# TensorE warm-up matmuls, batch 0 value-projection schedule, and the order of the first normalisation

A Trainium2 kernel in raw Bass, reviewed for correctness before it was run.

## The reference

~~~python
import numpy as np
import jax
import jax.numpy as jnp
def _softmax(x, axis=-1):
    return jax.nn.softmax(x, axis=axis)
def _gelu(x):
    return jax.nn.gelu(x, approximate=True)
def _silu(x):
    return jax.nn.silu(x)
def _sigmoid(x):
    return jax.nn.sigmoid(x)
def _layernorm(x, axis=-1, eps=1e-05):
    m = jnp.mean(x, axis=axis, keepdims=True)
    v = jnp.var(x, axis=axis, keepdims=True)
    return (x - m) / jnp.sqrt(v + eps)
def _scatter_add(tgt, idx, src, axis=0):
    return tgt.at[idx].add(src)
def _segment_sum(src, seg, n):
    return jax.ops.segment_sum(src, seg, n)
kernel_name = 'mk_conv_seq_d1_conv_nchw256_r2_2ba782'
def setup_inputs(seed: int=0):
    np.random.seed(seed)
    _w = jnp.asarray
    def _rec_inputs():
        import jax
        import jax.numpy as jnp
        _gk = jax.random.key(seed)
        x = -0.0002928 + 1 * jax.random.normal(jax.random.fold_in(_gk, 1), (4, 128, 32, 32), jnp.float32)
        return x
    x = _rec_inputs()
    def _L0_conv_setup():
        import jax, jax.numpy as jnp
        import numpy as np
        GN_GROUPS = 8
        GN_EPS = 1e-05
        def _group_norm(x, w, b):
            B, C, H, W = x.shape
            g = x.reshape(B, GN_GROUPS, C // GN_GROUPS, H * W)
            mean = g.mean(axis=(2, 3), keepdims=True)
            var = g.var(axis=(2, 3), keepdims=True)
            g = (g - mean) * jax.lax.rsqrt(var + GN_EPS)
            h = g.reshape(B, C, H * W)
            return h * w[None, :, None] + b[None, :, None]
        key = jax.random.key(seed)
        ks = jax.random.split(key, 11)
        B, C, H, W = (4, 128, 32, 32)
        s = 1.0 / np.sqrt(C)
        inp = {'x': jax.random.normal(ks[0], (B, C, H, W), dtype=jnp.float32), 'gn_w': jnp.ones((C,), jnp.float32), 'gn_b': jnp.zeros((C,), jnp.float32), 'qw': jax.random.normal(ks[1], (C, C), jnp.float32) * s, 'qb': jnp.zeros((C,), jnp.float32), 'kw': jax.random.normal(ks[2], (C, C), jnp.float32) * s, 'kb': jnp.zeros((C,), jnp.float32), 'vw': jax.random.normal(ks[3], (C, C), jnp.float32) * s, 'vb': jnp.zeros((C,), jnp.float32), 'pw': jax.random.normal(ks[4], (C, C), jnp.float32) * s, 'pb': jnp.zeros((C,), jnp.float32)}
        return inp
    _L0_conv_all = _L0_conv_setup()
    _L0_conv_in = {k: v for k, v in _L0_conv_all.items() if k in ('gn_w', 'gn_b', 'qw', 'qb', 'kw', 'kb', 'vw', 'vb', 'pw', 'pb')}
    del _L0_conv_all
    return {'x': x, 'L0_conv_gn_w': _L0_conv_in['gn_w'], 'L0_conv_gn_b': _L0_conv_in['gn_b'], 'L0_conv_qw': _L0_conv_in['qw'], 'L0_conv_qb': _L0_conv_in['qb'], 'L0_conv_kw': _L0_conv_in['kw'], 'L0_conv_kb': _L0_conv_in['kb'], 'L0_conv_vw': _L0_conv_in['vw'], 'L0_conv_vb': _L0_conv_in['vb'], 'L0_conv_pw': _L0_conv_in['pw'], 'L0_conv_pb': _L0_conv_in['pb']}
def reference(x, L0_conv_gn_w, L0_conv_gn_b, L0_conv_qw, L0_conv_qb, L0_conv_kw, L0_conv_kb, L0_conv_vw, L0_conv_vb, L0_conv_pw, L0_conv_pb):
    import jax
    import jax.numpy as jnp
    def _L0_conv_ref(x, gn_w, gn_b, qw, qb, kw, kb, vw, vb, pw, pb):
        import jax, jax.numpy as jnp
        import numpy as np
        GN_GROUPS = 8
        GN_EPS = 1e-05
        def _group_norm(x, w, b):
            B, C, H, W = x.shape
            g = x.reshape(B, GN_GROUPS, C // GN_GROUPS, H * W)
            mean = g.mean(axis=(2, 3), keepdims=True)
            var = g.var(axis=(2, 3), keepdims=True)
            g = (g - mean) * jax.lax.rsqrt(var + GN_EPS)
            h = g.reshape(B, C, H * W)
            return h * w[None, :, None] + b[None, :, None]
        B, C, H, W = x.shape
        h = _group_norm(x, gn_w, gn_b)
        q = jnp.einsum('oc,bcn->bon', qw, h) + qb[None, :, None]
        k = jnp.einsum('oc,bcn->bon', kw, h) + kb[None, :, None]
        v = jnp.einsum('oc,bcn->bon', vw, h) + vb[None, :, None]
        attn = jnp.einsum('bcn,bcm->bnm', q, k) / jnp.sqrt(jnp.asarray(C, x.dtype))
        attn = jax.nn.softmax(attn, axis=-1)
        out = jnp.einsum('bnm,bcm->bcn', attn, v)
        out = jnp.einsum('oc,bcn->bon', pw, out) + pb[None, :, None]
        return x + out.reshape(B, C, H, W)
    def _gn(v, G=32, eps=1e-05):
        B_, C_, H_, W_ = v.shape
        g = v.reshape(B_, G, C_ // G, H_, W_)
        m = jnp.mean(g, axis=(2, 3, 4), keepdims=True)
        s = jnp.var(g, axis=(2, 3, 4), keepdims=True)
        return ((g - m) / jnp.sqrt(s + eps)).reshape(v.shape)
    def _ln_c(v, eps=1e-06):
        m = jnp.mean(v, axis=1, keepdims=True)
        s = jnp.var(v, axis=1, keepdims=True)
        return (v - m) / jnp.sqrt(s + eps)
    def _ln_t(v, eps=1e-05):
        m = jnp.mean(v, axis=-1, keepdims=True)
        s = jnp.var(v, axis=-1, keepdims=True)
        return (v - m) / jnp.sqrt(s + eps)
    def _to_tokens(v):
        B_, C_, H_, W_ = v.shape
        return v.reshape(B_, C_, H_ * W_).transpose(0, 2, 1)
    def _from_tokens(t, like):
        B_, C_, H_, W_ = like.shape
        return t.transpose(0, 2, 1).reshape(B_, C_, H_, W_)
    x = _L0_conv_ref(x, L0_conv_gn_w, L0_conv_gn_b, L0_conv_qw, L0_conv_qb, L0_conv_kw, L0_conv_kb, L0_conv_vw, L0_conv_vb, L0_conv_pw, L0_conv_pb)
    return x
_drawn_inputs = setup_inputs
def setup_inputs(seed=0):
    import zlib
    import numpy as np
    out = dict(_drawn_inputs(seed))
    spreads = {'L0_conv_gn_w': (1.0, 0.2),
     'L0_conv_gn_b': (0.0, 0.1),
     'L0_conv_qb': (0.0, 0.734),
     'L0_conv_kb': (0.0, 0.8),
     'L0_conv_vb': (0.0, 0.1),
     'L0_conv_pb': (0.0, 0.1)}
    factors = {}
    for name, (base, spread) in spreads.items():
        noise = np.random.default_rng([zlib.crc32(name.encode()), seed]).standard_normal(out[name].shape)
        drawn = base * np.exp(spread * noise) if base else spread * noise
        out[name] = jnp.asarray(drawn.astype(out[name].dtype))
    for name, factor in factors.items():
        out[name] = (out[name] * factor).astype(out[name].dtype)
    return out
~~~

## The kernel before

This version passed the check below.

~~~python
from contextlib import ExitStack
import concourse.bass as bass
from concourse import mybir
from concourse.alu_op_type import AluOpType as ALU
F32 = mybir.dt.float32
F32R = mybir.dt.float32r
ACT = mybir.ActivationFunctionType
AX = mybir.AxisListType
P = 128
Q = 32
NQ = P // Q
GROUPS = 8
EPS = 1e-5
BANK = 512
LAG = 12
AHEAD = 2
V_STEP = LAG - 9
RING = 3
TAIL_SPLIT = (1, 1, 2, 1, 1, 2)
TAIL_MULTIPLIED = (1, 2, 1, 2, 2)
def build(nc, x, vectors, weights, out):
    B, C, N = x.shape
    CH = N // P
    KT = CH
    CQ = CH * Q
    HALVES = N // BANK
    PT = KT // 2
    GC = BANK // P
    VP = 2
    VT = KT // VP
    SCALE = float(C) ** -0.5
    CPG = C // GROUPS
    STEPS = B * CH
    L = B - 1
    PAIRS = CH // 2
    PN = 2 * P
    DIRECT = CH * L
    assert B > 2 and B % 2 == 0 and C == P and HALVES == 2 and 2 * NQ == CH and 2 * CQ == BANK and CQ * PT == N
    with ExitStack() as ctx:
        def sb(name, shape, dt=F32):
            return ctx.enter_context(nc.sbuf_tensor(name, shape, dt))
        def psum(name, shape):
            return ctx.enter_context(nc.psum_tensor(name, shape, F32))
        def sem(name):
            return ctx.enter_context(nc.semaphore(name))
        x_sb = sb("x_sb", [P, B, N])
        w_in = sb("w_in", [P, 4, P])
        QW, KW, PW, VW = range(4)
        cols = sb("cols", [P, 6])
        GNW, GNB, QB, KB, VB, PB = range(6)
        qb_scaled = sb("qb_scaled", [P, 1])
        out_bias = sb("out_bias", [P, 1])
        ident = sb("ident", [P, P])
        group_mean = sb("group_mean", [P, P])
        minus_half = sb("minus_half", [P, 1])
        warm = sb("warm", [P, 1])
        wqk_hi = sb("wqk_hi", [P, 2, P], F32R)
        wqk_lo = sb("wqk_lo", [P, 2, P], F32R)
        wpv = sb("wpv", [P, P])
        bn = sb("bn", [P, HALVES, 6])
        chan = sb("chan", [P, 2])
        gmean = sb("gmean", [P, 1])
        dmean = sb("dmean", [P, 1])
        cvar = sb("cvar", [P, 1])
        gvar = sb("gvar", [P, 1])
        rstd = sb("rstd", [P, 1])
        gscale = sb("gscale", [P, 1])
        gms = sb("gms", [P, 1])
        gshift = sb("gshift", [P, 1])
        h = sb("h", [P, 2, N])
        h_hi = sb("h_hi", [P, N], F32R)
        h_lo = sb("h_lo", [P, N], F32R)
        qk_hi = sb("qk_hi", [P, 2, N], F32R)
        qk_lo = sb("qk_lo", [P, 2, N], F32R)
        v_hi = sb("v_hi", [P, 2, KT, P], F32R)
        v_lo = sb("v_lo", [P, 2, KT, P], F32R)
        negmax = sb("negmax", [P, CH])
        den = sb("den", [P, CH])
        rden = sb("rden", [P, 2, CH])
        probs = sb("probs", [P, 2, N])
        pT = sb("pT", [P, NQ, KT, CQ])
        p_hi = sb("p_hi", [P, RING, PT, CQ], F32R)
        p_lo = sb("p_lo", [P, RING, PT, CQ], F32R)
        rden_bc = sb("rden_bc", [P, N])
        normed = sb("normed", [P, 2, BANK])
        vL_hi, vL_lo = (v[:, :].rearrange("p (t c) -> p t c", t=KT) for v in (h_hi, h_lo))
        rdenL_bc = h[:, (L + 1) % 2, :]
        blocks = [sb("blocks0", [P, NQ, KT, CH, Q]), None]
        with nc.sbuf_tensor("blocks1", [P, NQ, KT, CH, Q], F32) as blocks1:
            blocks[1] = blocks1
        pair_hi = sb("pair_hi", [P, 2, KT, 2, P], F32R)
        pair_lo = sb("pair_lo", [P, 2, KT, 2, P], F32R)
        S = psum("S", [P, 2, N])
        ACC = psum("ACC", [P, NQ, CQ])
        BC = psum("BC", [P, BANK])
        VT_PS = psum("VT_PS", [P, BANK])
        pair_out = [VT_PS[:, 0:PN], VT_PS[:, PN:2 * PN], VT_PS[:, 0:PN], ACC[:, 0, :]]
        x0_loaded = [sem(f"x0_loaded{f}") for f in range(HALVES)]
        xs_loaded, w_loaded, cols_loaded = map(sem, ("xs_loaded", "w_loaded", "cols_loaded"))
        ident_ready, gm_ready, half_ready = map(sem, ("ident_ready", "gm_ready", "half_ready"))
        qbs_ready, wqk_hi_ready, wqk_lo_ready = map(sem, ("qbs_ready", "wqk_hi_ready", "wqk_lo_ready"))
        pv_psum, wpv_ready, bias_ready = map(sem, ("pv_psum", "wpv_ready", "bias_ready"))
        bn_ready, chan_ready, gmean_psum, gmean_ready = map(sem, ("bn_ready", "chan_ready", "gmean_psum", "gmean_ready"))
        dmean_ready, cvar_ready, gvar_psum, gvar_ready = map(sem, ("dmean_ready", "cvar_ready", "gvar_psum", "gvar_ready"))
        rstd_ready, gscale_ready, gms_ready, gshift_ready = map(sem, ("rstd_ready", "gscale_ready", "gms_ready", "gshift_ready"))
        h_ready, h_hi_ready, h_lo_ready = map(sem, ("h_ready", "h_hi_ready", "h_lo_ready"))
        resid_ready = sem("resid_ready")
        k_psum, k_hi_ready, k_lo_ready = map(sem, ("k_psum", "k_hi_ready", "k_lo_ready"))
        q_psum, q_hi_ready, q_lo_ready = map(sem, ("q_psum", "q_hi_ready", "q_lo_ready"))
        v_psum, v_hi_ready, v_lo_ready = map(sem, ("v_psum", "v_hi_ready", "v_lo_ready"))
        scores_psum, negmax_ready, probs_ready, blocks_ready = map(sem, ("scores_psum", "negmax_ready", "probs_ready", "blocks_ready"))
        moved = [sem(f"moved{a}") for a in range(NQ)]
        MOVED = 16 * NQ
        p_hi_ready, p_lo_ready, part_done = map(sem, ("p_hi_ready", "p_lo_ready", "part_done"))
        rden_ready, bc_psum, bc_ready = map(sem, ("rden_ready", "bc_psum", "bc_ready"))
        pT_psum, pair_hi_ready, pair_lo_ready, pair_done = map(sem, ("pT_psum", "pair_hi_ready", "pair_lo_ready", "pair_done"))
        pair_normed, pair_out_ready = map(sem, ("pair_normed", "pair_out_ready"))
        normed_ready, out_ready, stored = map(sem, ("normed_ready", "out_ready", "stored"))
        def parts_of(c, lag, tail):
            t = c - CH * (L - 1) - lag
            if t < 0:
                return range(max(c - lag, 0), max(c - lag + 1, 0))
            first = CH * (L - 1) + sum(tail[:t])
            return range(first, first + sum(tail[t:t + 1]))
        def parts_split(c):
            return parts_of(c, LAG - AHEAD, TAIL_SPLIT)
        def parts_multiplied(c):
            return parts_of(c, LAG, TAIL_MULTIPLIED)
        block = ctx.enter_context(nc.Block())
        @block.sync
        def _(sp):
            for f in range(HALVES):
                cs = slice(BANK * f, BANK * (f + 1))
                sp.dma_start(x_sb[:, 0, cs], x[0, :, cs]).then_inc(x0_loaded[f], 16)
            sp.dma_start(cols[:, :], vectors).then_inc(cols_loaded, 16)
            sp.dma_start(w_in[:, :, :], weights.rearrange("n a b -> a n b")).then_inc(w_loaded, 16)
            sp.dma_start(x_sb[:, 1:B, :], x[1:B].rearrange("b c n -> c b n")).then_inc(xs_loaded, 16)
            for b in range(B):
                if b < L:
                    sp.wait_ge(blocks_ready, CH * (b + 1))
                    for a in range(NQ):
                        if b > 0:
                            sp.wait_ge(p_hi_ready, CH * (b - 1) + 2 * (a + 1))
                            sp.wait_ge(p_lo_ready, CH * (b - 1) + 2 * (a + 1))
                        for j in range(NQ):
                            sp.dma_start(pT[Q * j:Q * (j + 1), a].rearrange("p t n -> p (t n)"),
                                         blocks[b % 2][Q * a:Q * (a + 1), j].rearrange("p t c q -> p (t c q)"))\
                              .then_inc(moved[a], 16)
                if 0 < b < L:
                    sp.wait_ge(out_ready, 2 * b)
                    sp.dma_start(out[b - 1], x_sb[:, b - 1, :]).then_inc(stored, 16)
            sp.wait_ge(pair_out_ready, 2)
            sp.dma_start(out[L, :, 0:BANK], x_sb[:, L, 0:BANK]).then_inc(stored, 16)
            sp.wait_ge(out_ready, 2 * L)
            sp.dma_start(out[L - 1], x_sb[:, L - 1, :]).then_inc(stored, 16)
            for r in range(PAIRS // 2, PAIRS):
                sp.wait_ge(pair_out_ready, r + 1)
                cs = slice(PN * r, PN * (r + 1))
                sp.dma_start(out[L, :, cs], x_sb[:, L, cs]).then_inc(stored, 16)
            sp.wait_ge(stored, 16 * (B + PAIRS // 2))
        @block.tensor
        def _(pe):
            def group_means(b):
                pe.wait_ge(chan_ready, b + 1)
                pe.matmul(BC[:, 0:1], group_mean[:, :], chan[:, 0:1], start=True, stop=True).then_inc(gmean_psum, 1)
            def group_vars(b):
                pe.wait_ge(cvar_ready, b + 1)
                pe.matmul(BC[:, 2:3], group_mean[:, :], cvar[:, :], start=True, stop=True).then_inc(gvar_psum, 1)
            def project_k(b):
                if b > 0:
                    pe.wait_ge(probs_ready, CH * b - 1)
                for f in range(HALVES):
                    pe.wait_ge(h_hi_ready, HALVES * b + f + 1)
                    pe.wait_ge(h_lo_ready, HALVES * b + f + 1)
                    cs = slice(BANK * f, BANK * (f + 1))
                    pe.matmul(S[:, 0, cs], wqk_hi[:, 1, :], h_hi[:, cs], start=True, stop=False)
                    pe.matmul(S[:, 0, cs], wqk_lo[:, 1, :], h_hi[:, cs], start=False, stop=False)
                    pe.matmul(S[:, 0, cs], wqk_hi[:, 1, :], h_lo[:, cs], start=False, stop=True).then_inc(k_psum, 1)
            def project_q(b):
                if b > 0:
                    pe.wait_ge(probs_ready, CH * b)
                for f in range(HALVES):
                    cs = slice(BANK * f, BANK * (f + 1))
                    pe.matmul(S[:, 1, cs], wqk_lo[:, 0, :], h_hi[:, cs], start=True, stop=False)
                    pe.matmul(S[:, 1, cs], wqk_hi[:, 0, :], h_hi[:, cs], start=False, stop=False)
                    pe.matmul(S[:, 1, cs], wqk_hi[:, 0, :], h_lo[:, cs], start=False, stop=True).then_inc(q_psum, 1)
            def scores(c):
                b, i = c // CH, c % CH
                if i == 0:
                    pe.wait_ge(k_hi_ready, HALVES * (b + 1))
                    pe.wait_ge(k_lo_ready, HALVES * (b + 1))
                    pe.wait_ge(q_hi_ready, 2 * b + 1)
                    pe.wait_ge(q_lo_ready, 2 * b + 1)
                if i == 1:
                    pe.wait_ge(q_hi_ready, 2 * (b + 1))
                    pe.wait_ge(q_lo_ready, 2 * (b + 1))
                if c >= 2:
                    pe.wait_ge(probs_ready, c - 1)
                if c >= DIRECT + 2:
                    pe.wait_ge(pair_hi_ready, 2 * (c - 1 - DIRECT))
                    pe.wait_ge(pair_lo_ready, 2 * (c - 1 - DIRECT))
                qs = slice(P * i, P * (i + 1))
                for f in range(HALVES):
                    ks = slice(BANK * f, BANK * (f + 1))
                    pe.matmul(S[:, c % 2, ks], qk_hi[:, 0, qs], qk_hi[:, 1, ks], start=True, stop=False)
                    pe.matmul(S[:, c % 2, ks], qk_hi[:, 0, qs], qk_lo[:, 1, ks], start=False, stop=False)
                for f in range(HALVES):
                    ks = slice(BANK * f, BANK * (f + 1))
                    last = pe.matmul(S[:, c % 2, ks], qk_lo[:, 0, qs], qk_hi[:, 1, ks], start=False, stop=True)
                last.then_inc(scores_psum, 1)
            def value_part(m):
                b, n = m // CH, m % CH
                a, half = n // 2, n % 2
                if n == 0:
                    pe.wait_ge(v_hi_ready, VP * (b + 1))
                    pe.wait_ge(v_lo_ready, VP * (b + 1))
                if n % 4 == 0 and b > 0:
                    pe.wait_ge(normed_ready, 2 * (b - 1) + n // 4 + 1)
                pe.wait_ge(p_hi_ready, m + 1)
                pe.wait_ge(p_lo_ready, m + 1)
                for u in range(PT):
                    t = PT * half + u
                    pe.matmul(ACC[:, a, :], v_hi[:, b % 2, t, :], p_hi[:, m % RING, u, :], start=(t == 0), stop=False)
                    pe.matmul(ACC[:, a, :], v_hi[:, b % 2, t, :], p_lo[:, m % RING, u, :], start=False, stop=False)
                    last = pe.matmul(ACC[:, a, :], v_lo[:, b % 2, t, :], p_hi[:, m % RING, u, :],
                                     start=False, stop=(t == KT - 1))
                last.then_inc(part_done, 1)
            def broadcast_rden(k):
                b, g = k // 2, k % 2
                pe.wait_ge(rden_ready, k + 1)
                if k > 0:
                    pe.wait_ge(bc_ready, k)
                pe.wait_ge(gvar_ready, min(b + 3, B))
                for c in range(GC):
                    col = rden[:, b % 2, GC * g + c:GC * g + c + 1]
                    last = pe.transpose(BC[:, P * c:P * (c + 1)], col.to_broadcast([P, P]), ident[:, :])
                last.then_inc(bc_psum, 1)
            def transpose_probs(c):
                pe.wait_ge(probs_ready, c + 1)
                for t in range(KT):
                    last = pe.transpose(S[:, c % 2, P * t:P * (t + 1)], probs[:, c % 2, P * t:P * (t + 1)], ident[:, :])
                    if t % (KT // 2) == KT // 2 - 1:
                        last.then_inc(pT_psum, 1)
            def value_pair(r, half):
                if half == 0:
                    pe.wait_ge(v_hi_ready, VP * B)
                    pe.wait_ge(v_lo_ready, VP * B)
                    pe.wait_ge(pair_hi_ready, 4 * (r + 1))
                    pe.wait_ge(pair_lo_ready, 4 * (r + 1))
                    if r == 2:
                        pe.wait_ge(pair_normed, 2)
                    if r == 3:
                        pe.wait_ge(normed_ready, 2 * L - 1)
                for t in range(PT * half, PT * (half + 1)):
                    hi, lo = (p[:, r % 2, t].rearrange("p d q -> p (d q)") for p in (pair_hi, pair_lo))
                    pe.matmul(pair_out[r], vL_hi[:, t, :], hi, start=(t == 0), stop=False)
                    pe.matmul(pair_out[r], vL_hi[:, t, :], lo, start=False, stop=False)
                    last = pe.matmul(pair_out[r], vL_lo[:, t, :], hi, start=False, stop=(t == KT - 1))
                if half == 1:
                    last.then_inc(pair_done, 1)
            def value_tiles(b, p):
                if b + p > 0:
                    pe.wait_ge(v_hi_ready, VP * b + p)
                    pe.wait_ge(v_lo_ready, VP * b + p)
                for u in range(VT):
                    t = VT * p + u
                    last = pe.matmul(VT_PS[:, P * u:P * (u + 1)], h[:, b % 2, P * t:P * (t + 1)], wpv[:, :],
                                     start=True, stop=True)
                last.then_inc(v_psum, 1)
            pe.wait_ge(gm_ready, 3)
            group_means(0)
            group_vars(0)
            pe.wait_ge(w_loaded, 16)
            pe.wait_ge(gvar_ready, 1)
            pe.matmul(BC[:, 0:P], w_in[:, VW, :], w_in[:, PW, :], start=True, stop=True)
            pe.wait_ge(cols_loaded, 16)
            pe.matmul(BC[:, P:P + 1], w_in[:, PW, :], cols[:, VB:VB + 1], start=True, stop=True).then_inc(pv_psum, 1)
            pe.wait_ge(wqk_hi_ready, 2)
            pe.wait_ge(wqk_lo_ready, 2)
            project_k(0)
            project_q(0)
            pe.wait_ge(ident_ready, 1)
            for c in range(STEPS + 2):
                b, i = c // CH, c % CH
                if i == 0 and b < B:
                    for m in parts_multiplied(c):
                        value_part(m)
                if c < STEPS:
                    scores(c)
                if c == DIRECT + GC + 2:
                    broadcast_rden(2 * L)
                if c == STEPS:
                    broadcast_rden(2 * L + 1)
                if i != 0 or b == B:
                    for m in parts_multiplied(c)[:1]:
                        value_part(m)
                if c > DIRECT and c <= STEPS:
                    transpose_probs(c - 1)
                if i != 0 or b == B:
                    for m in parts_multiplied(c)[1:]:
                        value_part(m)
                if c >= DIRECT + 3:
                    value_pair((c - DIRECT - 3) // 2, (c - DIRECT - 3) % 2)
                if b < L and i == CH - 1:
                    project_k(b + 1)
                    project_q(b + 1)
                if 0 < b < B and i in (GC, GC + 1):
                    broadcast_rden(2 * (b - 1) + i - GC)
                if b < L and i == 2:
                    if b == 0:
                        pe.wait_ge(bias_ready, 1)
                        pe.wait_ge(wpv_ready, 1)
                    if b > 1:
                        pe.wait_ge(bc_ready, 2 * (b - 1))
                    group_means(b + 1)
                if b < L and i == 3:
                    group_vars(b + 1)
                if b < L and 0 <= i - V_STEP < VP:
                    if b == 0:
                        pe.wait_ge(wpv_ready, 1)
                    value_tiles(b, i - V_STEP)
                if b == L and i < VP:
                    value_tiles(L, i)
            value_pair(PAIRS - 1, 1)
        @block.scalar
        def _(act):
            def normalize_hi(b, f0, f1):
                act.wait_ge(gshift_ready, b + 1)
                if b > 0:
                    act.wait_ge(q_psum, HALVES * b)
                cs = slice(BANK * f0, BANK * f1)
                act.activation(h_hi[:, cs], x_sb[:, b, cs], ACT.Identity, bias=gshift[:, :], scale=gscale[:, :])\
                   .then_inc(h_hi_ready, f1 - f0)
            def add_k_bias(b):
                if b > 0:
                    act.wait_ge(scores_psum, CH * b)
                for f in range(HALVES):
                    act.wait_ge(k_psum, HALVES * b + f + 1)
                    cs = slice(BANK * f, BANK * (f + 1))
                    act.activation(qk_hi[:, 1, cs], S[:, 0, cs], ACT.Identity, bias=cols[:, KB:KB + 1])\
                       .then_inc(k_hi_ready, 1)
            def add_q_bias(b):
                for f in range(HALVES):
                    act.wait_ge(q_psum, 2 * b + f + 1)
                    cs = slice(BANK * f, BANK * (f + 1))
                    act.activation(qk_hi[:, 0, cs], S[:, 1, cs], ACT.Identity, bias=qb_scaled[:, :]).then_inc(q_hi_ready, 1)
            def exponentials(c):
                i = c % CH
                act.wait_ge(negmax_ready, c + 1)
                if c >= DIRECT + 2:
                    act.wait_ge(pT_psum, 2 * (c - 1 - DIRECT))
                elif c >= 2:
                    act.wait_ge(blocks_ready, c - 1)
                if c >= CH and i % GC == 0:
                    act.wait_ge(rden_ready, 2 * (c // CH - 1) + i // GC + 1)
                act.activation(probs[:, c % 2, :], S[:, c % 2, :], ACT.Exp, bias=negmax[:, i:i + 1],
                               accum_out=den[:, i:i + 1]).then_inc(probs_ready, 1)
            def split_probs(m):
                b, n = m // CH, m % CH
                a, half = n // 2, n % 2
                if half == 0:
                    act.wait_ge(moved[a], MOVED * (b + 1))
                if m >= RING:
                    act.wait_ge(part_done, m - RING + 1)
                    act.wait_ge(p_lo_ready, m - RING + 1)
                act.copy(p_hi[:, m % RING], pT[:, a, PT * half:PT * (half + 1), :]).then_inc(p_hi_ready, 1)
            def split_v(b, p):
                act.wait_ge(v_psum, VP * b + p + 1)
                if b == L:
                    act.copy(vL_hi[:, VT * p:VT * (p + 1), :],
                             VT_PS[:, :].rearrange("p (t c) -> p t c", t=VT)).then_inc(v_hi_ready, 1)
                    return
                if b > 1:
                    act.wait_ge(part_done, CH * (b - 1) - 1 + p)
                act.copy(v_hi[:, b % 2, VT * p:VT * (p + 1), :],
                         VT_PS[:, 0:VT * P].rearrange("p (t c) -> p t c", t=VT)).then_inc(v_hi_ready, 1)
            def split_pairs(c):
                r, d = (c - DIRECT) // 2, c % 2
                for f in range(2):
                    act.wait_ge(pT_psum, 2 * (c - DIRECT) + f + 1)
                    if c == DIRECT and f == 0:
                        for a in range(NQ):
                            act.wait_ge(moved[a], MOVED * (L - 1))
                    if r > 1:
                        act.wait_ge(pair_done, r - 1)
                        act.wait_ge(pair_lo_ready, 4 * (r - 1))
                    ts = slice(PT * f, PT * (f + 1))
                    act.copy(pair_hi[:, r % 2, ts, d, :], S[:, c % 2, BANK * f:BANK * (f + 1)]
                             .rearrange("p (t q) -> p t q", t=PT)).then_inc(pair_hi_ready, 1)
            act.wait_ge(half_ready, 1)
            act.activation(warm[:, :], minus_half[:, :], ACT.Exp)
            act.wait_ge(w_loaded, 16)
            act.mul(wqk_hi[:, 0, :], w_in[:, QW, :], SCALE).then_inc(wqk_hi_ready, 1)
            act.copy(wqk_hi[:, 1, :], w_in[:, KW, :]).then_inc(wqk_hi_ready, 1)
            for f in range(HALVES):
                normalize_hi(0, f, f + 1)
            act.wait_ge(qbs_ready, 1)
            add_k_bias(0)
            add_q_bias(0)
            for c in range(STEPS + 1):
                b, i = c // CH, c % CH
                if 0 < b < B and i == 0:
                    add_k_bias(b)
                    add_q_bias(b)
                if c > DIRECT:
                    split_pairs(c - 1)
                ahead = parts_split(c)
                for m in ahead[:1]:
                    split_probs(m)
                if c < STEPS:
                    exponentials(c)
                for m in ahead[1:]:
                    split_probs(m)
                if b < B and i == 1:
                    act.wait_ge(bias_ready, 1)
                    act.wait_ge(h_ready, HALVES * (b + 1))
                    act.wait_ge(h_hi_ready, HALVES * (b + 1))
                    act.activation(x_sb[:, b, :], x_sb[:, b, :], ACT.Identity, bias=out_bias[:, :])\
                       .then_inc(resid_ready, 1)
                if b < L and 0 <= i - V_STEP < VP:
                    split_v(b, i - V_STEP)
                if b == L and i < VP:
                    split_v(b, i)
                if 0 < b < B and i in (GC, GC + 1):
                    g = i - GC
                    act.wait_ge(bc_psum, 2 * (b - 1) + g + 1)
                    if b > 1:
                        act.wait_ge(normed_ready, 2 * (b - 1))
                    act.copy(rden_bc[:, BANK * g:BANK * (g + 1)], BC[:, :]).then_inc(bc_ready, 1)
                if c == DIRECT + GC + 2 or c == STEPS:
                    g = (c - DIRECT) // CH
                    act.wait_ge(bc_psum, 2 * L + g + 1)
                    act.wait_ge(v_psum, VP * L)
                    act.copy(rdenL_bc[:, BANK * g:BANK * (g + 1)], BC[:, :]).then_inc(bc_ready, 1)
                if b < L and i == CH - 3:
                    normalize_hi(b + 1, 0, HALVES)
        @block.vector
        def _(dve):
            def channel_stats(b, f):
                if b > 0:
                    dve.wait_ge(chan_ready, b)
                dve.bn_stats(bn[:, f, :], x_sb[:, b, BANK * f:BANK * (f + 1)]).then_inc(bn_ready, 1)
            def channel_means(b):
                dve.wait_ge(bn_ready, HALVES * (b + 1))
                if b > 0:
                    dve.wait_ge(gmean_psum, b)
                    dve.wait_ge(cvar_ready, b)
                dve.bn_aggr(chan[:, :], bn[:, :, :].rearrange("p a b -> p (a b)")).then_inc(chan_ready, 1)
            def channel_vars(b):
                dve.wait_ge(gmean_psum, b + 1)
                if b > 0:
                    dve.wait_ge(gms_ready, b)
                dve.tensor_copy(gmean[:, :], BC[:, 0:1]).then_inc(gmean_ready, 1)
                dve.wait_ge(gmean_ready, b + 1)
                dve.tensor_tensor(dmean[:, :], chan[:, 0:1], gmean[:, :], ALU.subtract).then_inc(dmean_ready, 1)
                dve.wait_ge(dmean_ready, b + 1)
                dve.scalar_tensor_tensor(cvar[:, :], dmean[:, :], dmean[:, 0:1], chan[:, 1:2], ALU.mult, ALU.add)\
                   .then_inc(cvar_ready, 1)
            def group_var(b):
                dve.wait_ge(gvar_psum, b + 1)
                dve.tensor_scalar(gvar[:, :], BC[:, 2:3], EPS, None, ALU.add).then_inc(gvar_ready, 1)
            def shift(b):
                dve.wait_ge(gscale_ready, b + 1)
                dve.tensor_tensor(gms[:, :], gmean[:, :], gscale[:, :], ALU.mult).then_inc(gms_ready, 1)
                dve.wait_ge(gms_ready, b + 1)
                dve.tensor_tensor(gshift[:, :], cols[:, GNB:GNB + 1], gms[:, :], ALU.subtract).then_inc(gshift_ready, 1)
            def normalize(b, f0, f1):
                dve.wait_ge(gshift_ready, b + 1)
                if b > 0:
                    dve.wait_ge(v_psum, VP * b)
                cs = slice(BANK * f0, BANK * f1)
                dve.tensor_scalar(h[:, b % 2, cs], x_sb[:, b, cs], gscale[:, :], gshift[:, :], ALU.mult, ALU.add)\
                   .then_inc(h_ready, f1 - f0)
            def split_k(b):
                for f in range(HALVES):
                    dve.wait_ge(k_hi_ready, HALVES * b + f + 1)
                    cs = slice(BANK * f, BANK * (f + 1))
                    dve.scalar_tensor_tensor(qk_lo[:, 1, cs], S[:, 0, cs], cols[:, KB:KB + 1], qk_hi[:, 1, cs].bitcast(F32),
                                             ALU.add, ALU.subtract).then_inc(k_lo_ready, 1)
            def split_q(b):
                for f in range(HALVES):
                    dve.wait_ge(q_hi_ready, 2 * b + f + 1)
                    cs = slice(BANK * f, BANK * (f + 1))
                    dve.scalar_tensor_tensor(qk_lo[:, 0, cs], S[:, 1, cs], qb_scaled[:, :], qk_hi[:, 0, cs].bitcast(F32),
                                             ALU.add, ALU.subtract).then_inc(q_lo_ready, 1)
            def row_max(c):
                i = c % CH
                dve.wait_ge(scores_psum, c + 1)
                dve.tensor_reduce(negmax[:, i:i + 1], S[:, c % 2, :], AX.X, ALU.max, negate=True)\
                   .then_inc(negmax_ready, 1)
            def transpose_blocks(c):
                b, i = c // CH, c % CH
                dve.wait_ge(probs_ready, c + 1)
                if i == 0 and b > 1:
                    for a in range(NQ):
                        dve.wait_ge(moved[a], MOVED * (b - 1))
                dve.transpose(blocks[b % 2][:, :, :, i, :].rearrange("p j t q -> p t j q"),
                              probs[:, c % 2, :].rearrange("p (t j q) -> p t j q", t=KT, j=NQ)).then_inc(blocks_ready, 1)
            def invert_denominators(c):
                b, i = c // CH, c % CH
                if i % GC == GC - 1:
                    g = i // GC
                    if b > 1:
                        dve.wait_ge(bc_psum, 2 * (b - 2) + g + 1)
                    dve.wait_ge(probs_ready, c + 1)
                    dve.reciprocal(rden[:, b % 2, GC * g:GC * (g + 1)], den[:, GC * g:GC * (g + 1)])\
                       .then_inc(rden_ready, 1)
            def divide(b, half):
                dve.wait_ge(part_done, CH * b + 4 * (half + 1))
                dve.wait_ge(bc_ready, 2 * (b + 1))
                if b > 0:
                    dve.wait_ge(out_ready, 2 * (b - 1) + half + 1)
                a = slice(2 * half, 2 * half + 2)
                dve.tensor_tensor(normed[:, half, :].rearrange("p (c a q) -> p c a q", c=CH, a=2),
                                  ACC[:, a, :].rearrange("p a (c q) -> p c a q", c=CH),
                                  rden_bc[:, :].rearrange("p (c a q) -> p c a q", c=CH, a=NQ)[:, :, a, :], ALU.mult)\
                   .then_inc(normed_ready, 1)
            def split_v(b, p):
                dve.wait_ge(v_hi_ready, VP * b + p + 1)
                ts = slice(VT * p, VT * (p + 1))
                hi, lo = (vL_hi, vL_lo) if b == L else (v_hi[:, b % 2], v_lo[:, b % 2])
                dve.tensor_tensor(lo[:, ts, :], VT_PS[:, :].rearrange("p (t c) -> p t c", t=VT),
                                  hi[:, ts, :].bitcast(F32), ALU.subtract).then_inc(v_lo_ready, 1)
            def split_pairs(c):
                r, d = (c - DIRECT) // 2, c % 2
                for f in range(2):
                    dve.wait_ge(pair_hi_ready, 2 * (c - DIRECT) + f + 1)
                    if r > 1:
                        dve.wait_ge(pair_done, r - 1)
                    ts = slice(PT * f, PT * (f + 1))
                    dve.tensor_tensor(pair_lo[:, r % 2, ts, d, :], S[:, c % 2, BANK * f:BANK * (f + 1)]
                                      .rearrange("p (t q) -> p t q", t=PT),
                                      pair_hi[:, r % 2, ts, d, :].bitcast(F32), ALU.subtract).then_inc(pair_lo_ready, 1)
            def finish_pair(r):
                dve.wait_ge(bc_ready, 2 * L + r // 2 + 1)
                dve.wait_ge(pair_done, max(r + 1, 2))
                cs = slice(PN * r, PN * (r + 1))
                dve.tensor_tensor(rdenL_bc[:, cs], pair_out[r], rdenL_bc[:, cs], ALU.mult).then_inc(pair_normed, 1)
                dve.wait_ge(pair_normed, r + 1)
                dve.wait_ge(resid_ready, B)
                dve.tensor_tensor(x_sb[:, L, cs], rdenL_bc[:, cs], x_sb[:, L, cs], ALU.add).then_inc(pair_out_ready, 1)
            dve.memset(minus_half[:, :], -0.5).then_inc(half_ready, 1)
            for f in range(HALVES):
                dve.wait_ge(x0_loaded[f], 16)
                channel_stats(0, f)
            channel_means(0)
            dve.wait_ge(cols_loaded, 16)
            dve.tensor_scalar(qb_scaled[:, :], cols[:, QB:QB + 1], SCALE, None, ALU.mult).then_inc(qbs_ready, 1)
            channel_vars(0)
            group_var(0)
            for w, scale in ((QW, SCALE), (KW, 1.0)):
                dve.wait_ge(wqk_hi_ready, w + 1)
                dve.scalar_tensor_tensor(wqk_lo[:, w, :], w_in[:, w, :], scale, wqk_hi[:, w, :].bitcast(F32),
                                         ALU.mult, ALU.subtract).then_inc(wqk_lo_ready, 1)
            shift(0)
            for f in range(HALVES):
                normalize(0, f, f + 1)
                dve.wait_ge(h_ready, f + 1)
                dve.wait_ge(h_hi_ready, f + 1)
                cs = slice(BANK * f, BANK * (f + 1))
                dve.tensor_tensor(h_lo[:, cs], h[:, 0, cs], h_hi[:, cs].bitcast(F32), ALU.subtract).then_inc(h_lo_ready, 1)
            dve.wait_ge(pv_psum, 1)
            dve.tensor_copy(wpv[:, :], BC[:, 0:P]).then_inc(wpv_ready, 1)
            dve.tensor_tensor(out_bias[:, :], BC[:, P:P + 1], cols[:, PB:PB + 1], ALU.add).then_inc(bias_ready, 1)
            split_k(0)
            split_q(0)
            for c in range(STEPS + 1):
                b, i = c // CH, c % CH
                if 0 < b < B and i == 0:
                    split_k(b)
                    split_q(b)
                    transpose_blocks(c - 1)
                    invert_denominators(c - 1)
                if b < L and i == 3:
                    channel_vars(b + 1)
                if c == DIRECT + 7:
                    finish_pair(0)
                    finish_pair(1)
                if c < STEPS:
                    row_max(c)
                if 0 < c <= DIRECT and i > 0:
                    transpose_blocks(c - 1)
                    invert_denominators(c - 1)
                if c > DIRECT:
                    invert_denominators(c - 1)
                    split_pairs(c - 1)
                if b < L and i == 3:
                    group_var(b + 1)
                if b < L and i == 4:
                    shift(b + 1)
                    normalize(b + 1, 0, HALVES)
                if LAG + 4 <= c < STEPS and (c - LAG) % 4 == 0:
                    m = c - LAG - 4
                    divide(m // CH, m % CH // 4)
                if b < L and i < HALVES:
                    if c == 0:
                        dve.wait_ge(xs_loaded, 16)
                    channel_stats(b + 1, i)
                if b < L and i == 1:
                    channel_means(b + 1)
                if b < L and 0 <= i - V_STEP < VP:
                    split_v(b, i - V_STEP)
                if b == L and i < VP:
                    split_v(b, i)
                if c == DIRECT + 7:
                    divide(L - 1, 0)
            divide(L - 1, 1)
            finish_pair(2)
            finish_pair(3)
        @block.gpsimd
        def _(pool):
            def group_scale(b):
                pool.wait_ge(gvar_ready, b + 1)
                if b > 0:
                    pool.wait_ge(h_ready, HALVES * b)
                    pool.wait_ge(h_hi_ready, HALVES * b)
                pool.tensor_tensor(rstd[:, :], gvar[:, :], minus_half[:, :], ALU.pow).then_inc(rstd_ready, 1)
                pool.wait_ge(rstd_ready, b + 1)
                pool.tensor_tensor(gscale[:, :], rstd[:, :], cols[:, GNW:GNW + 1], ALU.mult).then_inc(gscale_ready, 1)
            def split_h(b):
                pool.wait_ge(h_ready, HALVES * (b + 1))
                pool.wait_ge(h_hi_ready, HALVES * (b + 1))
                pool.wait_ge(q_psum, HALVES * b)
                pool.tensor_tensor(h_lo[:, :], h[:, b % 2, :], h_hi[:, :].bitcast(F32), ALU.subtract)\
                    .then_inc(h_lo_ready, HALVES)
            def split_probs(m):
                n = m % CH
                a, half = n // 2, n % 2
                pool.wait_ge(p_hi_ready, m + 1)
                pool.tensor_tensor(p_lo[:, m % RING], pT[:, a, PT * half:PT * (half + 1), :],
                                   p_hi[:, m % RING].bitcast(F32), ALU.subtract).then_inc(p_lo_ready, 1)
            def add_residual(b, half):
                pool.wait_ge(normed_ready, 2 * b + half + 1)
                pool.wait_ge(resid_ready, b + 1)
                xs = x_sb[:, b, :].rearrange("p (c h r) -> p c h r", c=CH, h=2)[:, :, half, :]
                pool.tensor_tensor(xs, normed[:, half, :].rearrange("p (c r) -> p c r", c=CH), xs, ALU.add)\
                    .then_inc(out_ready, 1)
            pool.memset(ident[:, :], 0.0).then_inc(gm_ready, 1)
            pool.wait_ge(gm_ready, 1)
            pool.affine_select(out=ident[:, :], in_=ident[:, :], compare_op=ALU.not_equal, fill=1.0, base=0,
                               pattern=[[-1, P]], channel_multiplier=1).then_inc(ident_ready, 1)
            gm = group_mean[:, :].rearrange("p (g c) -> p g c", g=GROUPS)
            pool.memset(group_mean[:, :], 1.0 / CPG).then_inc(gm_ready, 1)
            pool.wait_ge(gm_ready, 2)
            pool.affine_select(out=gm, in_=gm, compare_op=ALU.is_ge, fill=0.0, base=0,
                               pattern=[[-CPG, GROUPS], [0, CPG]], channel_multiplier=1).then_inc(ident_ready, 1)
            pool.wait_ge(ident_ready, 2)
            pool.affine_select(out=gm, in_=gm, compare_op=ALU.is_ge, fill=0.0, base=CPG - 1,
                               pattern=[[CPG, GROUPS], [0, CPG]], channel_multiplier=-1).then_inc(gm_ready, 1)
            pool.wait_ge(half_ready, 1)
            pool.wait_ge(cols_loaded, 16)
            group_scale(0)
            for c in range(STEPS + 1):
                b, i = c // CH, c % CH
                for m in parts_split(c):
                    split_probs(m)
                if b < L and i == 3:
                    group_scale(b + 1)
                if b < L and i == CH - 3:
                    split_h(b + 1)
                if c >= LAG + 4 and (c - LAG) % 4 == 0 and c < STEPS:
                    m = c - LAG - 4
                    add_residual(m // CH, m % CH // 4)
                if c == DIRECT + 7:
                    add_residual(L - 1, 0)
            add_residual(L - 1, 1)
def kernel(x, L0_conv_gn_w, L0_conv_gn_b, L0_conv_qw, L0_conv_qb, L0_conv_kw, L0_conv_kb,
           L0_conv_vw, L0_conv_vb, L0_conv_pw, L0_conv_pb):
    import numpy as np
    import concourse.bacc as bacc
    from concourse.bass_utils import run_bass_kernel_spmd
    B, C, H, W = x.shape
    given = {
        "x": np.asarray(x).reshape(B, C, H * W),
        "vectors": np.stack([L0_conv_gn_w, L0_conv_gn_b, L0_conv_qb, L0_conv_kb, L0_conv_vb, L0_conv_pb], axis=1),
        "weights": np.stack([np.transpose(L0_conv_qw), np.transpose(L0_conv_kw), np.transpose(L0_conv_pw), L0_conv_vw]),
    }
    arrays = {name: np.ascontiguousarray(a) for name, a in given.items()}
    nc = bacc.Bacc("TRN2", target_bir_lowering=False, num_devices=1)
    ins = {n: nc.dram_tensor(n, a.shape, mybir.dt.from_np(a.dtype), kind="ExternalInput").ap()
           for n, a in arrays.items()}
    out = nc.dram_tensor("out", arrays["x"].shape, F32, kind="ExternalOutput").ap()
    build(nc, **ins, out=out)
    got = run_bass_kernel_spmd(nc, [arrays], core_ids=[0])
    return got.results[0]["out"].reshape(B, C, H, W)
~~~

## The change

The change aims to shorten the start of the kernel. TensorE runs throwaway identity matmuls into the idle `VT_PS` bank while inputs and weights arrive, so that its clock gate has opened before the first projections. Batch 0's value tiles and their hi/lo split move from steps 3 and 4 to steps 5 and 6 through `v_step(b)`, because nothing multiplies by them until step 12. VectorE also normalises both halves of batch 0 before it computes either `h_lo` half, so it does not stall between them on ScalarE.

~~~diff
--- before.py
+++ after.py
@@ -14,8 +14,9 @@
 BANK = 512
 LAG = 12
 AHEAD = 2
 V_STEP = LAG - 9
+WARM_UP = (12, 14)
 RING = 3
 TAIL_SPLIT = (1, 1, 2, 1, 1, 2)
 TAIL_MULTIPLIED = (1, 2, 1, 2, 2)
 def build(nc, x, vectors, weights, out):
@@ -115,8 +116,10 @@
         rden_ready, bc_psum, bc_ready = map(sem, ("rden_ready", "bc_psum", "bc_ready"))
         pT_psum, pair_hi_ready, pair_lo_ready, pair_done = map(sem, ("pT_psum", "pair_hi_ready", "pair_lo_ready", "pair_done"))
         pair_normed, pair_out_ready = map(sem, ("pair_normed", "pair_out_ready"))
         normed_ready, out_ready, stored = map(sem, ("normed_ready", "out_ready", "stored"))
+        def v_step(b):
+            return CH - VP - 1 if b == 0 else V_STEP
         def parts_of(c, lag, tail):
             t = c - CH * (L - 1) - lag
             if t < 0:
                 return range(max(c - lag, 0), max(c - lag + 1, 0))
@@ -266,16 +269,22 @@
                     t = VT * p + u
                     last = pe.matmul(VT_PS[:, P * u:P * (u + 1)], h[:, b % 2, P * t:P * (t + 1)], wpv[:, :],
                                      start=True, stop=True)
                 last.then_inc(v_psum, 1)
+            def warm_up(n):
+                pe.wait_ge(ident_ready, 1)
+                for _ in range(n):
+                    pe.matmul(VT_PS[:, 0:P], ident[:, :], ident[:, :], start=True, stop=True)
+            warm_up(WARM_UP[0])
             pe.wait_ge(gm_ready, 3)
             group_means(0)
             group_vars(0)
             pe.wait_ge(w_loaded, 16)
             pe.wait_ge(gvar_ready, 1)
             pe.matmul(BC[:, 0:P], w_in[:, VW, :], w_in[:, PW, :], start=True, stop=True)
             pe.wait_ge(cols_loaded, 16)
             pe.matmul(BC[:, P:P + 1], w_in[:, PW, :], cols[:, VB:VB + 1], start=True, stop=True).then_inc(pv_psum, 1)
+            warm_up(WARM_UP[1])
             pe.wait_ge(wqk_hi_ready, 2)
             pe.wait_ge(wqk_lo_ready, 2)
             project_k(0)
             project_q(0)
@@ -314,12 +323,12 @@
                         pe.wait_ge(bc_ready, 2 * (b - 1))
                     group_means(b + 1)
                 if b < L and i == 3:
                     group_vars(b + 1)
-                if b < L and 0 <= i - V_STEP < VP:
+                if b < L and 0 <= i - v_step(b) < VP:
                     if b == 0:
                         pe.wait_ge(wpv_ready, 1)
-                    value_tiles(b, i - V_STEP)
+                    value_tiles(b, i - v_step(b))
                 if b == L and i < VP:
                     value_tiles(L, i)
             value_pair(PAIRS - 1, 1)
         @block.scalar
@@ -416,10 +425,10 @@
                     act.wait_ge(h_ready, HALVES * (b + 1))
                     act.wait_ge(h_hi_ready, HALVES * (b + 1))
                     act.activation(x_sb[:, b, :], x_sb[:, b, :], ACT.Identity, bias=out_bias[:, :])\
                        .then_inc(resid_ready, 1)
-                if b < L and 0 <= i - V_STEP < VP:
-                    split_v(b, i - V_STEP)
+                if b < L and 0 <= i - v_step(b) < VP:
+                    split_v(b, i - v_step(b))
                 if b == L and i < VP:
                     split_v(b, i)
                 if 0 < b < B and i in (GC, GC + 1):
                     g = i - GC
@@ -554,8 +563,9 @@
                                          ALU.mult, ALU.subtract).then_inc(wqk_lo_ready, 1)
             shift(0)
             for f in range(HALVES):
                 normalize(0, f, f + 1)
+            for f in range(HALVES):
                 dve.wait_ge(h_ready, f + 1)
                 dve.wait_ge(h_hi_ready, f + 1)
                 cs = slice(BANK * f, BANK * (f + 1))
                 dve.tensor_tensor(h_lo[:, cs], h[:, 0, cs], h_hi[:, cs].bitcast(F32), ALU.subtract).then_inc(h_lo_ready, 1)
@@ -597,10 +607,10 @@
                         dve.wait_ge(xs_loaded, 16)
                     channel_stats(b + 1, i)
                 if b < L and i == 1:
                     channel_means(b + 1)
-                if b < L and 0 <= i - V_STEP < VP:
-                    split_v(b, i - V_STEP)
+                if b < L and 0 <= i - v_step(b) < VP:
+                    split_v(b, i - v_step(b))
                 if b == L and i < VP:
                     split_v(b, i)
                 if c == DIRECT + 7:
                     divide(L - 1, 0)
~~~

## The check

The check is the build for the chip, then a run in the instruction-level simulator with its race detector on. The run must end, and the outputs must be finite and agree with the reference within bounds. The ways it can end:

A. it passes
B. a data race: two accesses to the same memory (SBUF, PSUM or DRAM) that nothing orders, a PSUM bank conflict among them
C. a semaphore race: a wait that different increments can meet, or an increment or clear that is not ordered with a wait and can change what the wait sees
D. deadlock or hang: instructions wait on each other for ever, whether the build finds the cycle, the simulator stops, or the run times out
E. NaN or inf turns up in an output or on the way
F. wrong values: finite, but they differ from the reference by more than the check allows
G. a read of memory that was never written or still holds another tile's data, or an access out of bounds
H. the build refuses the kernel: no space, an operand or instruction that the hardware rules do not allow, or a check of the builder such as low-precision accumulation
I. the chip stops the program with an error

## The review, before the run

Constants: CH = 8, VP = 2, HALVES = 2, L = 3, STEPS = 32, DIRECT = 24 and V_STEP = 3. `v_step(0)` is 8 - 2 - 1 = 5, and it is 3 for batches 1 and 2.

**Value schedule against VectorE's program order (least trusted).** TensorE now issues `value_tiles(0, 0)` at c = 5 and `value_tiles(0, 1)` at c = 6. ScalarE and VectorE run `split_v(0, 0)` and `split_v(0, 1)` at the same steps. The other consumer of `v_psum` early in the loop is VectorE's `normalize`, which the change leaves alone:

- `if b < L and i == 4:` calls `shift(b + 1)` and `normalize(b + 1, 0, HALVES)`.
- Inside it, `if b > 0: dve.wait_ge(v_psum, VP * b)`.

At c = 4 this is `normalize(1, ...)`, which waits for `v_psum` >= 2. Only `value_tiles` increments `v_psum`, once per call, and `warm_up` adds nothing. The wait therefore needs both calls for batch 0.

- VectorE at c = 4 has issued `row_max(4)` and `transpose_blocks(3)`, then stops at `v_psum` >= 2.
- TensorE reaches c = 5. `scores(5)` needs `probs_ready` >= 4, which holds. `value_tiles(0, 0)` runs and `v_psum` becomes 1.
- TensorE reaches c = 6. `scores(6)` needs `probs_ready` >= 5; `exponentials(4)` supplies it from `row_max(4)`. `value_tiles(0, 1)` then waits for `v_hi_ready` >= 1 and `v_lo_ready` >= 1.
- `v_lo_ready` comes from VectorE's `split_v(0, 0)` at c = 5, behind the blocked c = 4.
- `v_hi_ready` comes from ScalarE's `split_v(0, 0)` at c = 5, behind `exponentials(5)`. That waits for `negmax_ready` >= 6, which is `row_max(5)` on VectorE at c = 5, also behind the blocked wait.

The cycle is VectorE to TensorE to VectorE, with a second arm through ScalarE. Program order fixes it, so timing cannot avoid it. In the old schedule `split_v(0, 0)` ran at c = 3 and `value_tiles(0, 1)` at c = 4, so `v_psum` reached 2 without needing VectorE beyond step 3.

The wait is also stronger than this call's data requires: `normalize(1)` writes `h[:, 1]`, while batch 0's value tiles read `h[:, 0]`. The count still blocks.

**Other waits on the way to that point.** `group_vars(1)` needs `channel_vars(1)`, issued at c = 3. `group_scale(1)` needs `h_ready` and `h_hi_ready` >= 2, both given before the loop. `shift(1)` therefore passes, and VectorE does arrive at the blocking wait.

**Warm-up matmuls.** `pe.wait_ge(ident_ready, 1)` follows the `affine_select` that completes `ident`. The second `ident_ready` increment comes later from the same engine, so it cannot stand in for the first. GpSimd does not wait on TensorE there, so no cycle forms.

`VT_PS[:, 0:P]` has no reader until `value_tiles(0, 0)`, a later `start=True` write on the same engine. `VT_PS` is its own bank: S takes 4, ACC 2, BC 1 and VT_PS 1. The Trainium skill's PSUM page says `first_mm` clears bits over the whole bank in the quadrants written; no other group is open in that bank. The operands are finite fp32.

**VectorE start order.** Both `normalize(0, ...)` calls precede the `h_lo` loop, which still waits for `h_ready` and `h_hi_ready` at f + 1. The counts and regions are unchanged.

**Batches 1 to 3.** Batches 1 and 2 keep steps 3 and 4. `normalize(2)` at c = 12 needs `v_psum` >= 4, given at c = 11 and 12, with `split_v(1, 0)` on VectorE at c = 11. Batch 3 uses the unchanged `i < VP` branch.

**Numerics and build.** No operand form is new apart from the fp32 identity matmul, and the file already uses fp32 matmuls.

Chances: A 2%, B 1%, C 1%, D 94%, E 0.5%, F 0.5%, G 0.5%, H 0.5%, I 0%.

Forecast: D.

## The result

The version deadlocked.

~~~text
DeadlockException: Deadlock detected!
simulate(): machine quiescent with 5 timeline(s) still parked — deadlock:
  core 0 I-1196: parked on SemWait { wait: SyncWait { sync_type: semaphore, id: 140, ant_name: Some("negmax_ready"), wait_mode: sem_ge_imm, wait_value: Some(6), wait_reg: None }, receive_overhead_ns: 4 }
  core 0 I-1591: parked on SemWait { wait: SyncWait { sync_type: semaphore, id: 136, ant_name: Some("v_psum"), wait_mode: sem_ge_imm, wait_value: Some(2), wait_reg: None }, receive_overhead_ns: 11 }
  core 0 I-1908: parked on SemWait { wait: SyncWait { sync_type: semaphore, id: 126, ant_name: Some("h_ready"), wait_mode: sem_ge_imm, wait_value: Some(4), wait_reg: None }, receive_overhead_ns: 8 }
  core 0 I-262: parked on SemWait { wait: SyncWait { sync_type: semaphore, id: 137, ant_name: Some("v_hi_ready"), wait_mode: sem_ge_imm, wait_value: Some(1), wait_reg: None }, receive_overhead_ns: 12 }
  core 0 I-58: parked on SemWait { wait: SyncWait { sync_type: semaphore, id: 142, ant_name: Some("blocks_ready"), wait_mode: sem_ge_imm, wait_value: Some(8), wait_reg: None }, receive_overhead_ns: 0 }
  Core 0: DVE waits for PE, PE waits for ACT, ACT waits for DVE.
  Core 0: DVE is stuck at I-1591 (EventSemaphore, just before kernel.py:481): v_psum (Sem136) is 1 and must be >= 2. PE I-266 (Matmult, kernel.py:270) would add 1, but comes 4 instructions after I-262, where PE is stuck; 6 more instructions would add to it.
  Core 0: PE is stuck at I-262 (EventSemaphore, just before kernel.py:270): v_hi_ready (Sem137) is 0 and must be >= 1. ACT I-1199 (TensorCopy, kernel.py:384) would add 1, but comes 2 instructions after I-1196, where ACT is stuck; 7 more instructions would add to it.
  Core 0: ACT is stuck at I-1196 (EventSemaphore, just before kernel.py:365): negmax_ready (Sem140) is 5 and must be >= 6. DVE I-1594 (TensorReduce, kernel.py:498) would add 1, but comes 2 instructions after I-1591, where DVE is stuck; 26 more instructions would add to it.
  Core 0: SP is stuck at I-58 (DMACopy, kernel.py:149): blocks_ready (Sem142) is 4 and must be >= 8. DVE I-1596 (StreamTranspose, kernel.py:506) would add 1, but comes 3 instructions after I-1591, where DVE is stuck; 19 more instructions would add to it.
  Core 0: PL is stuck at I-1908 (EventSemaphore, just before kernel.py:634): h_ready (Sem126) is 2 and must be >= 4. DVE I-1592 (TensorScalarPtr, kernel.py:481) would add 2, but comes 1 instruction after I-1591, where DVE is stuck; 2 more instructions would add to it.
~~~

## The repair

A later version passed the same check. Against the failing version:

~~~diff
--- before.py
+++ after.py
@@ -475,8 +475,8 @@
                 dve.tensor_tensor(gshift[:, :], cols[:, GNB:GNB + 1], gms[:, :], ALU.subtract).then_inc(gshift_ready, 1)
             def normalize(b, f0, f1):
                 dve.wait_ge(gshift_ready, b + 1)
-                if b > 0:
-                    dve.wait_ge(v_psum, VP * b)
+                if b > 1:
+                    dve.wait_ge(v_psum, VP * (b - 1))
                 cs = slice(BANK * f0, BANK * f1)
                 dve.tensor_scalar(h[:, b % 2, cs], x_sb[:, b, cs], gscale[:, :], gshift[:, :], ALU.mult, ALU.add)\
                    .then_inc(h_ready, f1 - f0)
~~~

## Why

**The fault.** The change moves batch 0's value tiles but leaves in place a wait that counts them. `v_step(b)` returns `CH - VP - 1 if b == 0`, which is 8 - 2 - 1 = 5. So `value_tiles(0, 0)` and `value_tiles(0, 1)` move from c = 3 and 4 to c = 5 and 6. Both `split_v` halves on ScalarE and VectorE move to the same steps. VectorE's `normalize(b + 1, 0, HALVES)` stays at i = 4, and inside it stands `dve.wait_ge(v_psum, VP * b)`. At c = 4 that is `normalize(1, ...)`, so the wait asks for 2. Only `value_tiles` adds to `v_psum`, one per call.

**Code order on each engine.**
- VectorE at c = 4 runs `row_max(4)`, then `transpose_blocks(3)`, `invert_denominators(3)` and `shift(1)`, then reaches the `v_psum` wait. `row_max(5)` and `split_v(0, 0)` come later, at c = 5.
- ScalarE at c = 5 runs `exponentials(5)` first and `split_v(0, 0)` after it.
- TensorE runs `value_tiles(0, 0)` at c = 5, which needs no split. At c = 6 it runs `scores(6)`, then `value_tiles(0, 1)`, which waits for `v_hi_ready` >= 1 before its matmuls.

**Who waits for whom.** VectorE waits for the second `v_psum` increment, which lies behind TensorE's `v_hi_ready` wait. TensorE waits for ScalarE's `split_v(0, 0)`, which lies behind ScalarE's wait for `negmax_ready` >= 6. That sixth increment is `row_max(5)`, behind VectorE's own wait. The tool prints the same ring: "DVE waits for PE, PE waits for ACT, ACT waits for DVE."

The printed values fit. `v_psum` is 1, from `value_tiles(0, 0)`. `negmax_ready` is 5, from `row_max(0)` to `row_max(4)`. `blocks_ready` is 4, from `transpose_blocks(0)` to `transpose_blocks(3)`. GpSimd (waiting for `h_ready` >= 4 in `split_h(1)`) and SyncE (waiting for `blocks_ready` >= 8 in batch 0) are stuck behind VectorE and are not part of the ring. TensorE would next have waited for `v_lo_ready` >= 1, which is also behind VectorE.

Before the change, `value_tiles(0, 1)` at c = 4 needed the splits of c = 3 only. VectorE issues its part of those before c = 4, so the count could reach 2.

**The repair.** It makes the wait `if b > 1:` with `dve.wait_ge(v_psum, VP * (b - 1))`. `normalize(b)` writes `h[:, b % 2, cs]`, which last held batch b - 2. The value tiles of batches 0 to b - 2 make VP * (b - 1) increments, so this count covers the tiles that read the buffer.
- Batch 1 writes `h[:, 1]` for the first time, so no wait is needed.
- Batch 2, at c = 12, waits for 2, which is complete at c = 6.
- Batch 3, at c = 20, waits for 4, which is complete at c = 12.

This is a cure. The old count asked for one batch more than the double buffer needs, and the hazard that does exist is still guarded. The repaired version passed with the race detector on.

**What has nothing to do with it.** `WARM_UP`, `warm_up` and VectorE's split start loop are still in the passing version. `v_step`, which moved the increments and so is half of the fault, stays too: the later schedule works once the wait has the right count. Setting `v_step(0)` back to `V_STEP` should also break the ring, since it restores the old steps (not run).

**Not settled.** No timing is shown, so nothing here says whether the change saves any.

## On a chip

It would hang on a chip as well: the ring lies in the program order of three engines (TensorE may pull weight loads ahead, but its matmuls keep program order) and in semaphore counts, so no timing avoids it. The Trainium skill's "Debugging Trainium Hangs" lists an unsatisfiable set of semaphore waits among the causes of kernel hangs, and there the run would end in an execution timeout; no chip run is shown.

## The review in hindsight

The review was right. The deciding step was to look beyond the edited lines for another early reader of the semaphore whose increments had moved: "The other consumer of `v_psum` early in the loop is VectorE's `normalize`, which the change leaves alone". It then put numbers in, `v_psum` >= 2 at c = 4 against calls now at c = 5 and 6, and followed each engine's order until the wait closed on itself.

Its predicted values agree with the tool: `v_psum` at 1, TensorE waiting for `v_hi_ready` >= 1, ScalarE waiting for `negmax_ready` >= 6. It also remarked that the wait is "stronger than this call's data requires", because `normalize(1)` writes `h[:, 1]` and batch 0's tiles read `h[:, 0]`. The repair rests on exactly that.

One difference is of emphasis. The review calls the path through `v_lo_ready` the cycle and the ScalarE path "a second arm". TensorE waits for `v_hi_ready` first, so the tool reports the ScalarE path. Both close on the same VectorE wait.

## What to carry to other kernels

When work is moved to a later loop step, list every wait on each semaphore that the work increments, including waits in functions the change does not touch, and compare each waiter's step with the new producer step. If a wait now stands earlier in its own engine's order than something the producer depends on, the engines form a ring. For a buffer used in alternation, derive the count from the batch that last held that slot: with two slots, waiting for batch b - 1 instead of b - 2 can pass for a long time and then deadlock when the schedule moves.
